# A change to a kernel

A Trainium2 kernel in raw Bass. Each change is traced through the code before it is run; then its result is given, and at the end why.

## The inputs

The reference program's inputs, by name, type and shape:

~~~text
x: float32 [8, 224, 512]
ctx_1024: float32 [8, 750, 512]
L0_attn_Wq: float32 [512, 512]
L0_attn_Wk: float32 [512, 512]
L0_attn_Wv: float32 [512, 512]
L0_attn_Wo: float32 [512, 512]
L0_attn_G1: float32 [512, 32]
L0_attn_G2: float32 [32, 512]
L0_attn_gamma: float32 [512]
L0_attn_beta: float32 [512]
L0_attn_theta: float32 [16, 1, 32]
L0_xattn_w_q: float32 [512, 512]
L0_xattn_w_kv: float32 [512, 1024]
L0_xattn_w_proj: float32 [512, 512]
L0_xattn_w_rel: float32 [1, 16]
L0_ffn_w_gate: float32 [2048, 512]
L0_ffn_w_up: float32 [2048, 512]
L0_ffn_w_down: float32 [512, 2048]
~~~

## The kernel

This version passes the check below. Parts that the changes do not touch are left out, as marked.

~~~python
import math
from contextlib import ExitStack
import concourse.bass as bass
from concourse import mybir
F32 = mybir.dt.float32
F32R = mybir.dt.float32r
BF16 = mybir.dt.bfloat16
I32 = mybir.dt.int32
ALU = mybir.AluOpType
ACT = mybir.ActivationFunctionType
AX = mybir.AxisListType
P = 128
D = 512
KT = D // P
HD = 32
HG = P // HD
NG = D // P
H = HG * NG
NT = 2
EPS = 1e-5
DMA = 16
MAGIC = 12582912.0
class BankUses:
    def __init__(self, start, order):
        self.start, self.order = start, order
    def after(self, name):
        return self.start + self.order.index(name) + 1
def wait_count(eng, sem, value):
    if not (isinstance(value, int) and value <= 0):
        eng.wait_ge(sem, value)
def wait_apart(eng, sem, value, passed):
    eng.wait_ge(sem, value)
    eng.sem_inc(passed, 1)
def products(nc, out, left, right, chunks, first=True, last=True):
    terms = [(i, j, c) for c in chunks for i, j in ((0, 0), (0, 1), (1, 0))]
    for n, (i, j, c) in enumerate(terms):
        ins = nc.tensor.matmul(out, left(i, c), right(j, c), start=first and n == 0,
                               stop=last and n == len(terms) - 1)
    return ins
def self_attention(nc, sems, x, Wq, Wk, Wv, Wo, G1, G2, gamma, beta, theta, x1, ffn_weights, w_abs):
    B, N, _ = x.shape
    T = N // NT
    FW = math.prod(ffn_weights[0].shape) // (B * P)
    TRI = N + T
    with ExitStack() as ctx:
        sb = lambda name, shape, dt=F32: ctx.enter_context(nc.sbuf_tensor("sa_" + name, shape, dt))
        ps = lambda name, shape: ctx.enter_context(nc.psum_tensor("sa_" + name, shape, F32))
        sem = lambda name: sems.enter_context(nc.semaphore("sa_" + name))
        ident = sb("ident", [P, P])
        ones = sb("ones", [P, P])
        mask = sb("mask", [T, TRI])
        rows = sb("rows", [P, 4 * NT, D])
        w_raw = rows[:].rearrange("p (a k) n -> p a k n", a=2)
        y, x_res, x_sum, o = (rows[0:T, NT * n:NT * (n + 1)] for n in range(4))
        w_hi = sb("w_hi", [P, 4, KT, D], F32R)
        w_lo = sb("w_lo", [P, 4, KT, D], F32R)
        g1_raw = sb("g1_raw", [P, KT, HD])
        g1 = sb("g1", [P, 2, KT, P], F32R)
        g2_raw = sb("g2_raw", [P, D])
        g2 = sb("g2", [P, D], F32R)
# ... lines 61 to 65 left out
        cs = sb("cs", [P, 2, NG, N])
        eps_half = sb("eps_half", [T, 2])
        x_raw = sb("x_raw", [T, NT, D])
        xn = sb("xn", [T, NT, D])
        x_st = sb("x_st", [T, NT, 6])
        x_mv = sb("x_mv", [T, NT, 2])
        x_ve = sb("x_ve", [T, NT])
        x_rs = sb("x_rs", [T, NT])
        xT_hi = sb("xT_hi", [P, KT, N], F32R)
        xT_lo = sb("xT_lo", [P, KT, N], F32R)
# ... lines 76 to 85 stand in the diff
        sg = sb("sg", [T, NT, D])
        y_st = sb("y_st", [T, NT, 6])
        y_mv = sb("y_mv", [T, NT, 2])
        y_ve = sb("y_ve", [T, NT])
# ... lines 90 to 99 stand in the diff
        w_split_hi, w_split_lo = sem("w_split_hi"), sem("w_split_lo")
        g_split = sem("g_split")
# ... lines 102 to 133 stand in the diff
            def load_x(b):
                if not (isinstance(b, int) and b == 0):
                    sp.wait_ge(xn_ready, NT * b)
                sp.dma_start(x_raw[:], x_rows[b]).then_inc(x_in, DMA)
            def load_residual(b):
                if not (isinstance(b, int) and b == 0):
# ... lines 140 to 142 left out
            def load_ffn_parts(b):
                if not (isinstance(b, int) and b == 0):
                    sp.wait_ge(fw_summed, 3 * b)
                for n, part in enumerate(fw_parts):
                    rows = part.shape[1] // P
                    sp.dma_start(fw[:, n].rearrange("p (a k) -> p a k", a=rows),
                                 part[b].rearrange("(p a) k -> p a k", a=rows)).then_inc(fw_in, DMA)
# ... lines 150 to 152 left out
            for n, w in enumerate((Wq, Wk, Wv, Wo)):
# ... lines 154 to 156 left out
                if n == 0:
                    sp.dma_start(g1_raw[:], G1.rearrange("(k p) n -> p k n", p=P)).then_inc(small_in, DMA)
                    for r in range(HG):
                        sp.dma_start(g2_raw[HD * r:HD * (r + 1), :], G2).then_inc(small_in, DMA)
# ... lines 161 to 163 left out
            with sp.Fori(0, B - 1) as b:
                load_x(b + 1)
                load_residual(b)
                load_ffn_parts(b)
            load_residual(B - 1)
            load_ffn_parts(B - 1)
        @block.gpsimd
        def _(pool):
# ... lines 172 to 181 stand in the diff
                nc.gpsimd.affine_select(out=mask[:, c:c + T], in_=mask[:, c:c + T], compare_op=ALU.is_ge, fill=0.0,
                                        base=0, pattern=[[1, T]], channel_multiplier=-1).then_inc(const_made, 1)
            def rstd(b, mv, ve, rs, ready, veps, done, eps=EPS):
                wait_apart(pool, ready, NT * (b + 1), pool_passed)
                nc.gpsimd.tensor_scalar(ve[:], mv[:, :, 1], eps, None, ALU.add).then_inc(veps, 1)
                pool.wait_ge(veps, b + 1)
                nc.gpsimd.tensor_tensor(rs[:], ve[:], eps_half[:], ALU.pow).then_inc(done, 1)
            def finish(b):
                pool.wait_ge(res_in, DMA * (b + 1))
                pool.wait_ge(o_ready, NT * b)
                for t in range(NT):
                    add = nc.gpsimd.tensor_tensor(x_sum[:, t], x_res[:, t], beta_b[:], ALU.add)
                add.then_inc(beta_added, 1)
                rstd(b, y_mv, y_ve, y_rs, y_meanvar, y_veps, y_rstd, 4 * EPS)
                pool.wait_ge(o_ready, NT * (b + 1))
                pool.dma_start(x1_rows[b], o).then_inc(stored, DMA)
            def add_sums(b):
                pool.wait_ge(fw_summed, 3 * (b + 1))
                wait_count(pool, fw_added, b)
# ... lines 201 to 260 stand in the diff
            act.wait_ge(table_step, 8)
# ... lines 262 to 284 stand in the diff
            def statistics(b):
                dve.wait_ge(x_in, DMA * (b + 1))
                for t in range(NT):
                    V.bn_stats(x_st[:, t], x_raw[:, t]).then_inc(x_stats, 1)
            def mean_and_variance(b):
                wait_apart(dve, x_stats, NT * (b + 1), dve_passed)
                for t in range(NT):
                    V.bn_aggr(x_mv[:, t], x_st[:, t]).then_inc(x_meanvar, 1)
            def normalise(b):
                dve.wait_ge(x_meanvar, NT * (b + 1))
                dve.wait_ge(x_rstd, b + 1)
# ... lines 296 to 338 stand in the diff
                for t in range(NT):
                    V.bn_aggr(y_mv[:, t], y_st[:, t]).then_inc(y_meanvar, 1)
                for t in range(NT):
                    dve.wait_ge(y_meanvar, NT * b + t + 1)
                    V.scalar_tensor_tensor(out=y[:, t], in0=y[:, t], scalar=y_mv[:, t, 0:1], in1=gamma_b[:],
                                           op0=ALU.subtract, op1=ALU.mult).then_inc(y_scaled, 1)
            def finish_output(b):
                dve.wait_ge(y_rstd, b + 1)
                dve.wait_ge(beta_added, b + 1)
                wait_count(dve, stored, DMA * b)
                for t in range(NT):
                    dve.wait_ge(y_scaled, NT * b + t + 1)
                    V.scalar_tensor_tensor(out=o[:, t], in0=y[:, t], scalar=y_rs[:, t:t + 1], in1=x_sum[:, t],
                                           op0=ALU.mult, op1=ALU.add).then_inc(o_ready, 1)
            def split_t(b):
# ... lines 354 to 363 stand in the diff
                for g in range(NG):
                    for c in range(2):
                        last = V.tensor_scalar(angle[:, c, g], pos[:], theta_c[:, g:g + 1], None, ALU.mult)
                last.then_inc(table_step, 1)
                dve.wait_ge(table_step, 2)
# ... lines 369 to 371 left out
                for c in range(2):
                    last = V.tensor_scalar(turns[:, c], angle[:, c], 1 / two_pi, 0.25 if c == 0 else 0.0, ALU.mult, ALU.add)
                last.then_inc(table_step, 1)
                dve.wait_ge(table_step, 3)
                V.tensor_scalar(turns[:], turns[:], MAGIC, -MAGIC, ALU.add, ALU.add).then_inc(table_step, 1)
                angle2, turns2 = (a[:].rearrange("p c g n -> p (c g n)") for a in (angle, turns))
                for n, part in enumerate((high, middle, two_pi - high - middle)):
                    dve.wait_ge(table_step, 4 + n)
                    V.scalar_tensor_tensor(out=angle2, in0=turns2, scalar=-part, in1=angle2, op0=ALU.mult,
                                           op1=ALU.add).then_inc(table_step, 1)
                dve.wait_ge(table_step, 7)
                LIMIT = 3.1415925
                V.tensor_scalar(angle[:, 0], angle[:, 0], math.pi / 2, LIMIT, ALU.add, ALU.min)
                V.tensor_scalar(angle[:, 1], angle[:, 1], -LIMIT, LIMIT, ALU.max, ALU.min).then_inc(table_step, 1)
            def split_weight(n):
                dve.wait_ge(w_split_hi, n + 1)
                V.tensor_tensor(w_lo[:, n], w_raw[:, n % 2], w_hi[:, n].bitcast(F32), ALU.subtract).then_inc(w_split_lo, 1)
            def split_gate_weights():
                dve.wait_ge(small_in, 7 * DMA)
                for k in range(KT):
                    wide = g1_raw[:, k].unsqueeze(1).broadcast_to([P, HG, HD])
                    V.tensor_copy(g1[:, 0, k].rearrange("p (r e) -> p r e", r=HG), wide)
                V.tensor_copy(g2[:], g2_raw[:]).then_inc(g_split, 1)
                dve.wait_ge(g_split, 1)
                for k in range(KT):
                    wide = g1_raw[:, k].unsqueeze(1).broadcast_to([P, HG, HD])
                    V.tensor_tensor(g1[:, 1, k].rearrange("p (r e) -> p r e", r=HG), wide,
                                    g1[:, 0, k].rearrange("p (r e) -> p r e", r=HG).bitcast(F32), ALU.subtract)
                for r in (2, 3):
# ... lines 401 to 573 stand in the diff
    T = N // NT
    KB = 125
    NK = S // KB
    SEG = S // 2 + 1
    OVER = 2 * SEG - S
    NB = NK // 2
    PARTS = 3 * HD
# ... lines 581 to 583 left out
    SCALE = HD ** -0.5
    DEN = 256
    LAST = NG - 1
    fill = {
        (0, 0): ["A:K2"], (0, 1): ["B:K2"], (0, 3): ["A:X", "B:X"],
        (1, 0): ["A:K3"], (1, 1): ["B:K3"], (1, 2): ["A:q0", "B:r0"], (1, 3): ["A:r1", "B:r2"], (1, 4): ["A:r3", "B:r4"],
        (2, 0): ["A:r5", "B:q1"], (2, 1): ["A:K0"], (2, 2): ["B:K0"], (2, 3): ["A:q2"],
        (3, 0): ["A:K1"], (3, 1): ["B:K1"], (3, 2): ["B:q3"],
    }
    values = ["A:V0", "B:V1", "A:V2", "B:V3", "A:V4", "B:V5"]
# ... lines 594 to 610 left out
    def before_loop():
        return {r: BankUses(0, o[0]) for r, o in order3.items()}
    def in_loop(b):
        return {r: BankUses(len(o[0]) + len(o[1]) * b, o[1]) for r, o in order3.items()}
    def after_loop():
        return {r: BankUses(len(o[0]) + len(o[1]) * (B - 1), o[2]) for r, o in order3.items()}
    with ExitStack() as ctx:
        sb = lambda name, shape, dt=F32: ctx.enter_context(nc.sbuf_tensor("xa_" + name, shape, dt))
        ps = lambda name, shape: ctx.enter_context(nc.psum_tensor("xa_" + name, shape, F32))
        sem = lambda name: sems.enter_context(nc.semaphore("xa_" + name))
        ident = sb("ident", [P, P])
        ones = sb("ones", [P, P])
        eps_half = sb("eps_half", [T, 2])
        w_hi = sb("w_hi", [P, 4, KT, D], F32R)
        w_lo = sb("w_lo", [P, 4, KT, D], F32R)
# ... lines 626 to 636 left out
        xn = sb("xn", [T, NT, D])
        x_st = sb("x_st", [T, NT, 6])
        x_mv = sb("x_mv", [T, NT, 2])
        x_ve = sb("x_ve", [T, NT])
        x_rs = sb("x_rs", [T, NT])
        xT_hi = sb("xT_hi", [P, KT, N], F32R)
        xT_lo = sb("xT_lo", [P, KT, N], F32R)
# ... lines 644 to 646 left out
        oT_hi = sb("oT_hi", [P, NG, N], F32R)
        oT_lo = sb("oT_lo", [P, NG, N], F32R)
# ... lines 649 to 656 left out
        psO = ps("psO", [P, 512])
        psR = ps("psR", [P, 2, 512])
        bank = {"A": psR[:, 0], "B": psR[:, 1]}
        w_in = [sem("w_in0"), sem("w_in1")]
        w_split_hi, w_split_lo = sem("w_split_hi"), sem("w_split_lo")
        const_made, wr_in, bias_step, rows_in = sem("const_made"), sem("wr_in"), sem("bias_step"), sem("rows_in")
        c_in, x_in, res_in, stored = sem("c_in"), sem("x_in"), sem("res_in"), sem("stored")
        x_stats, x_meanvar, x_veps, x_rstd, xn_ready = (sem(n) for n in ("x_stats", "x_meanvar", "x_veps", "x_rstd", "xn_ready"))
        dve_passed, pool_passed, sp_passed = sem("dve_passed"), sem("pool_passed"), sem("sp_passed")
        full = {r: sem("full_" + r) for r in "AB"}
        high = {r: sem("high_" + r) for r in "AB"}
        read = {r: sem("read_" + r) for r in "AB"}
# ... lines 669 to 674 left out
        den_ready, o_ready, oT_hi_ready, oT_ready = (sem(n) for n in ("den_ready", "o_ready", "oT_hi_ready", "oT_ready"))
# ... lines 676 to 684 left out
        def _(sp):
# ... lines 686 to 689 left out
            def pack_keys(b, g, u):
                n = NG * b + g
                for r in "AB":
                    wait_apart(sp, read[r], u[r].after(f"K{g}"), sp_passed)
# ... lines 694 to 699 left out
            def pack_queries(b, pair, u):
# ... lines 701 to 704 left out
                gs = slice(2 * pair, 2 * pair + 2)
# ... lines 706 to 746 left out
        def _(pool):
# ... lines 748 to 762 left out
            def rstd(b):
                wait_apart(pool, x_meanvar, NT * (b + 1), pool_passed)
                nc.gpsimd.tensor_scalar(x_ve[:], x_mv[:, :, 1], EPS, None, ALU.add).then_inc(x_veps, 1)
                pool.wait_ge(x_veps, b + 1)
                nc.gpsimd.tensor_tensor(x_rs[:], x_ve[:], eps_half[:], ALU.pow).then_inc(x_rstd, 1)
# ... lines 768 to 860 left out
        def _(dve):
# ... lines 862 to 865 left out
            def normalise(b):
# ... lines 867 to 877 left out
            def take(name, b, u, nb):
# ... lines 879 to 883 left out
                if what[0] == "K":
                    cols = slice(seg * SEG, (seg + 1) * SEG)
                    src, hi, lo = bank[r][:, 0:SEG], k_st[:, 0, cols], k_st[:, 1, cols]
                elif what[0] == "r":
                    cols = slice(int(number) * KB, (int(number) + 1) * KB)
                    src, hi, lo = bank[r][:, 0:KT * KB].rearrange("p (k n) -> p k n", k=KT), cT_hi[:, :, cols], cT_lo[:, :, cols]
                elif what[0] == "X":
                    ks = slice(2 * seg, 2 * seg + 2)
# ... lines 892 to 908 left out
            def divide(b, s):
# ... lines 910 to 914 left out
                half = P // 2
                V.tensor_tensor(o_f[0:half], psO[0:half, 0:N], den[half:P], ALU.mult)
                V.tensor_tensor(o_f[half:P], psO[half:P, 0:N], den[0:half], ALU.mult).then_inc(o_ready, 1)
            def slot(s, b, u, last):
                n = NG * b + s
                for j in range(HG):
                    items = maxima_at[j] if maxima_in(s, last) else ()
# ... lines 922 to 989 left out
        def _(pe):
            M = nc.tensor
# ... lines 992 to 1140 left out
def ternary_ffn(nc, sems, x2, w_gate, w_up, w_down, w_abs, out):
    rows = x2.shape[0] * x2.shape[1]
    TILES = rows // P
    I = w_gate.shape[0]
    CW = 512
    NC = I // CW
# ... lines 1147 to 1151 left out
    WP = WN // PARTS
    QMAX = 127.0
    TINY = 1e-5
    with ExitStack() as ctx:
        sb = lambda name, shape, dt=F32: ctx.enter_context(nc.sbuf_tensor("ff_" + name, shape, dt))
        ps = lambda name, shape, dt=F32: ctx.enter_context(nc.psum_tensor("ff_" + name, shape, dt))
        sem = lambda name: sems.enter_context(nc.semaphore("ff_" + name))
        ones = sb("ones", [P, P])
        ident = sb("ident", [P, P], BF16)
# ... lines 1161 to 1171 left out
        x_mv = sb("x_mv", [P, 2])
        x_ve = sb("x_ve", [P, 1])
        x_rs = sb("x_rs", [P, 1])
        xn = sb("xn", [P, D])
# ... lines 1176 to 1183 left out
        gate = sb("gate", [P, 2, CW])
# ... lines 1185 to 1200 left out
        const_made = sem("const_made")
# ... lines 1202 to 1206 left out
        x_stats, x_meanvar, x_veps, x_rstd, xn_ready = (sem(n) for n in ("x_stats", "x_meanvar", "x_veps", "x_rstd", "xn_ready"))
# ... lines 1208 to 1260 left out
            def rstd(i):
                wait_apart(pool, x_meanvar, i + 1, pool_passed)
                nc.gpsimd.tensor_scalar(x_ve[:], x_mv[:, 1:2], EPS, None, ALU.add).then_inc(x_veps, 1)
                pool.wait_ge(x_veps, i + 1)
                nc.gpsimd.tensor_tensor(x_rs[:], x_ve[:], eps_half[:], ALU.pow).then_inc(x_rstd, 1)
# ... lines 1266 to 1291 left out
            def silu(i, c):
                act.wait_ge(gu_full, NC * i + c + 1)
                if c == 0:
                    act.wait_ge(deq_ready, i + 1)
                if not (is_first(i) and c < 2):
                    act.wait_ge(h_ready, NC * i + c - 1)
                nc.scalar.activation(gate[:, c % 2], psG[:, c % 2], ACT.Silu, scale=deq[:, 0:1]).then_inc(gate_ready, 1)
# ... lines 1299 to 1346 left out
            def statistics(i):
                dve.wait_ge(x_in, DMA * (i + 1))
                V.bn_stats(x_st[:], x_raw[:]).then_inc(x_stats, 1)
                wait_apart(dve, x_stats, i + 1, dve_passed)
                V.bn_aggr(x_mv[:], x_st[:]).then_inc(x_meanvar, 1)
            def normalise(i):
                dve.wait_ge(x_meanvar, i + 1)
                dve.wait_ge(x_rstd, i + 1)
                V.tensor_scalar(xn[:], x_raw[:], x_mv[:, 0:1], x_rs[:], ALU.subtract, ALU.mult).then_inc(xn_ready, 1)
                dve.wait_ge(xn_ready, i + 1)
                V.tensor_reduce(x_big[:], xn[:], AX.X, ALU.max, apply_absolute_value=True).then_inc(x_big_ready, 1)
# ... lines 1358 to 1481 left out
            def turn_x(i):
                pe.wait_ge(xq_ready, i + 1)
                wait_count(pe, xq_T_ready, i)
                for k in range(KT):
                    last = M.transpose(psX[:, k * P:(k + 1) * P], xq[:, k * P:(k + 1) * P], ident[:])
                last.then_inc(xq_turned, 1)
# ... lines 1488 to 1538 left out
def decoder_layer(nc, x, context, Wq, Wk, Wv, Wo, G1, G2, gamma, beta, theta, w_q, w_kv, w_proj, w_rel,
                  w_gate, w_up, w_down, out):
    x1 = nc.dram_tensor("x1_dram", x.shape, F32, kind="Internal").ap()
    x2 = nc.dram_tensor("x2_dram", x.shape, F32, kind="Internal").ap()
# ... lines 1543 to 1568 left out
~~~

## The check

Each version is built for the chip and then run in the instruction-level simulator with its race detector on. The run must end, and the outputs must be finite and agree with the reference within bounds. A version can fail by a data race, a semaphore race, a deadlock, NaN or inf, wrong values, a read of memory that it has not written, or a refusal by the build. The simulator fills memory that was never written with NaN and refuses most reads of bytes that still belong to an earlier tile. The race detector takes semaphore waits and drains, with what follows from them, as order. Queue order serves between TensorE's matmuls and transposes, except in the row-tile case below; on another engine it does not order a compute instruction's write after an earlier compute instruction's read, whatever the distance. It also counts as data races, when nothing orders them, two engines on one PSUM bank and 32-partition quadrant, reads included; two matmuls from different row tiles of one tiling mode into one bank and quadrant; and two Pool instructions in which different Q7 cores both read or both write the same 16 partitions, the cores being counted from each operand's start partition. A wait on an engine's compute instruction covers its earlier compute instructions. Most reads of SBUF or PSUM bytes last written under another tensor's name are refused, padding included.

## Change 1, to the kernel above

~~~diff
--- before.py
+++ after.py
@@ -76,10 +76,10 @@
         sq = sb("sq", [P, 2, 2, N])
         angle = sb("angle", [P, 2, NG, N])
         turns = sb("turns", [P, 2, NG, N])
-        q_own = sb("q_own", [P, NG, 2, HG, N])
+        q_rot = sb("q_rot", [P, NG, 2, N])
         k_rot = sb("k_rot", [P, NG, 2, N])
         v = sb("v", [T, NT, D])
-        et = sb("et", [T, 4, TRI])
+        et = sb("et", [T, 2, HG, TRI])
         oT_hi = sb("oT_hi", [P, NG, N], F32R)
         oT_lo = sb("oT_lo", [P, NG, N], F32R)
         t4 = sb("t4", [P, N], F32R)
@@ -90,10 +90,10 @@
         y_rs = sb("y_rs", [T, NT])
         fw = sb("fw", [P, 3, FW])
         fw_sum = sb("fw_sum", [P, 3])
-        psA = ps("psA", [P, 2, 512])
-        psP = ps("psP", [P, 2, 512])
-        psE = ps("psE", [P, 2, 512])
-        psO = ps("psO", [P, 2, 512])
+        psR = ps("psR", [P, 3, 512])
+        psE = ps("psE", [P, HG, 512])
+        psO = ps("psO", [P, 512])
+        bank = {r: psR[:, n] for n, r in enumerate("ABC")}
         w_in = [sem("w_in0"), sem("w_in1")]
         small_in, theta_in = sem("small_in"), sem("theta_in")
         const_made = sem("const_made")
@@ -102,32 +102,40 @@
         table_step, table_sin = sem("table_step"), sem("table_sin")
         x_in, res_in = sem("x_in"), sem("res_in")
         x_stats, x_meanvar, x_veps, x_rstd, xn_ready = (sem(n) for n in ("x_stats", "x_meanvar", "x_veps", "x_rstd", "xn_ready"))
-        xT_hi_ready, xT_lo_ready = sem("xT_hi_ready"), sem("xT_lo_ready")
+        xT_hi_ready = sem("xT_hi_ready")
         sq_ready, rot_ready = sem("sq_ready"), sem("rot_ready")
         v_ready = sem("v_ready")
-        e_full, masked, et_free = sem("e_full"), sem("masked"), sem("et_free")
+        e_full, masked, attended = sem("e_full"), sem("masked"), sem("attended")
         oT_hi_ready, oT_lo_ready = sem("oT_hi_ready"), sem("oT_lo_ready")
-        t4_hi_ready, t4_lo_ready = sem("t4_hi_ready"), sem("t4_lo_ready")
-        sg_ready, y_gated, y_stats, y_meanvar, y_veps, y_rstd, y_scaled = (
-            sem(n) for n in ("sg_ready", "y_gated", "y_stats", "y_meanvar", "y_veps", "y_rstd", "y_scaled"))
+        t4_hi_ready = sem("t4_hi_ready")
+        y_stats, y_meanvar, y_veps, y_rstd, y_scaled = (
+            sem(n) for n in ("y_stats", "y_meanvar", "y_veps", "y_rstd", "y_scaled"))
         beta_added, o_ready, stored = sem("beta_added"), sem("o_ready"), sem("stored")
         dve_passed, pool_passed = sem("dve_passed"), sem("pool_passed")
         fw_in, fw_summed, fw_added = sem("fw_in"), sem("fw_summed"), sem("fw_added")
-        full = {r: sem("full_" + r) for r in ("A", "P0", "P1")}
-        order = {
-            "A": (["X", "V"], ["X", "V", "Y"], ["Y"]),
-            "P0": (["QK0", "QK2", "T"], ["QK0", "QK2", "G0", "T"], ["G0"]),
-            "P1": (["QK1", "QK3"], ["QK1", "QK3", "G1"], ["G1"]),
-        }
-        def before_loop():
-            return {r: BankUses(0, o3[0]) for r, o3 in order.items()}
-        def in_loop(b):
-            return {r: BankUses(len(o3[0]) + len(o3[1]) * b, o3[1]) for r, o3 in order.items()}
-        def after_loop():
-            return {r: BankUses(len(o3[0]) + len(o3[1]) * (B - 1), o3[2]) for r, o3 in order.items()}
+        full = {r: sem("full_" + r) for r in "ABC"}
+        read = {r: sem("read_" + r) for r in "ABC"}
+        place = {"Y0": "A", "Y1": "B", "X0": "C", "X1": "A", "G0": "B", "G1": "C",
+                 "QK0": "A", "QK1": "B", "QK2": "C", "V0": "A", "QK3": "B", "V1": "C", "T": "A"}
+        phases = (["X0", "X1", "QK0", "QK1", "QK2", "V0", "QK3", "V1", "T"],
+                  ["X0", "X1", "G0", "G1", "QK0", "QK1", "QK2", "V0", "QK3", "V1", "T"],
+                  ["Y0", "Y1", "X0", "X1", "G0", "G1", "QK0", "QK1", "QK2", "V0", "QK3", "V1", "T"],
+                  ["Y0", "Y1", "G0", "G1"],
+                  ["Y0", "Y1"])
+        order = {r: [[n for n in names if place[n] == r] for names in phases] for r in "ABC"}
+        def uses(phase, b=1):
+            def start(o):
+                before = sum(len(names) for names in o[:min(phase, 2)])
+                return before if phase < 2 else before + len(o[2]) * (b - 1) if phase == 2 else (
+                    before + len(o[2]) * (B - 2) + (len(o[3]) if phase == 4 else 0))
+            return {r: BankUses(start(o), o[phase]) for r, o in order.items()}
+        def filled(eng, name, u):
+            eng.wait_ge(full[place[name]], u[place[name]].after(name))
+        def taken(eng, name, u):
+            eng.wait_ge(read[place[name]], u[place[name]].after(name))
         x_rows = x.rearrange("b (t p) d -> b p t d", t=NT)
         x1_rows = x1.rearrange("b (t p) d -> b p t d", t=NT)
-        CONSTS = 9
+        CONSTS = 8
         block = ctx.enter_context(nc.Block())
         @block.sync
         def _(sp):
@@ -172,10 +180,9 @@
             nc.gpsimd.memset(ones[:], 1.0).then_inc(const_made, 1)
             nc.gpsimd.memset(mask[:], 1.0).then_inc(const_made, 1)
             nc.gpsimd.memset(eps_half[:], -0.5).then_inc(const_made, 1)
-            nc.gpsimd.memset(q_own[:], 0.0).then_inc(const_made, 1)
             nc.gpsimd.memset(w_abs, 0.0).then_inc(const_made, 1)
             nc.gpsimd.iota(pos_i[:], [[1, N]], base=0, channel_multiplier=0).then_inc(const_made, 1)
-            pool.wait_ge(const_made, 6)
+            pool.wait_ge(const_made, 5)
             nc.gpsimd.affine_select(out=ident[:], in_=ones[:], compare_op=ALU.is_equal, fill=0.0, base=0,
                                     pattern=[[1, P]], channel_multiplier=-1).then_inc(const_made, 1)
             for c in (0, N):
@@ -201,60 +208,84 @@
                 nc.gpsimd.tensor_tensor(w_abs, w_abs, fw_sum[:], ALU.add).then_inc(fw_added, 1)
             rstd(0, x_mv, x_ve, x_rs, x_meanvar, x_veps, x_rstd)
             pool.wait_ge(small_in, 7 * DMA)
-            with pool.Fori(0, B - 1) as b:
+            rstd(1, x_mv, x_ve, x_rs, x_meanvar, x_veps, x_rstd)
+            add_sums(0)
+            with pool.Fori(1, B - 1) as b:
                 rstd(b + 1, x_mv, x_ve, x_rs, x_meanvar, x_veps, x_rstd)
-                finish(b)
+                finish(b - 1)
                 add_sums(b)
+            finish(B - 2)
+            add_sums(B - 1)
             finish(B - 1)
-            add_sums(B - 1)
             pool.wait_ge(stored, B * DMA)
         @block.scalar
         def _(act):
             def split_weight(n):
                 act.wait_ge(w_in[n % 2], DMA * (n // 2 + 1))
                 nc.scalar.activation(w_hi[:, n], w_raw[:, n % 2], ACT.Copy).then_inc(w_split_hi, 1)
-            def turn_x(b, u):
-                act.wait_ge(full["A"], u["A"].after("X"))
+            def turn_x(half, b, u):
+                filled(act, f"X{half}", u)
                 if not (isinstance(b, int) and b == 0):
-                    act.wait_ge(full["P0"], u["P0"].after("QK0") - 1)
-                nc.scalar.activation(xT_hi[:].rearrange("p (a k) n -> p a (k n)", a=2), psA[:, :, 0:2 * N],
+                    act.wait_ge(full["A"], u["A"].after("X1") - 1)
+                    act.wait_ge(full["C"], u["C"].after("X0") - 1)
+                ks = slice(2 * half, 2 * half + 2)
+                nc.scalar.activation(xT_hi[:, ks], bank[place[f"X{half}"]][:, 0:2 * N].rearrange("p (k n) -> p k n", k=2),
                                      ACT.Copy).then_inc(xT_hi_ready, 1)
             def silu(g, b, u):
                 n = NG * b + g
-                r = f"P{g % 2}"
-                act.wait_ge(full[r], u[r].after(f"QK{g}"))
+                r = place[f"QK{g}"]
+                filled(act, f"QK{g}", u)
                 if not (isinstance(b, int) and b == 0 and g < 2):
                     act.wait_ge(rot_ready, n - 1)
-                nc.scalar.activation(sq[:, g % 2], psP[:, g % 2, 0:2 * N].rearrange("p (a n) -> p a n", a=2),
-                                     ACT.Silu).then_inc(sq_ready, 1)
-            def copy_v(b, u):
-                act.wait_ge(full["A"], u["A"].after("V"))
-                act.wait_ge(et_free, 4 + H * b)
-                nc.scalar.activation(v[:], psA[0:T, :, :], ACT.Copy).then_inc(v_ready, 1)
+                nc.scalar.activation(sq[:, g % 2], bank[r][:, 0:2 * N].rearrange("p (a n) -> p a n", a=2),
+                                     ACT.Silu).then_inc(read[r], 1)
+            def copy_v(t, b, u):
+                r = place[f"V{t}"]
+                filled(act, f"V{t}", u)
+                wait_count(act, attended, NG * b)
+                nc.scalar.activation(v[:, t], bank[r][0:T, :], ACT.Copy).then_inc(read[r], 1)
             def copy_t(b, u):
-                act.wait_ge(full["P0"], u["P0"].after("T"))
-                if not (isinstance(b, int) and b == 0):
-                    act.wait_ge(full["P1"], u["P1"].after("G1"))
-                nc.scalar.activation(t4[:], psP[:, 0, 0:N], ACT.Copy).then_inc(t4_hi_ready, 1)
-            def split_o(b):
-                act.wait_ge(et_free, 4 + H * (b + 1))
-                nc.scalar.activation(oT_hi[:].rearrange("p (a g) n -> p a (g n)", a=2), psO[:, :, 0:2 * N],
+                filled(act, "T", u)
+                nc.scalar.activation(t4[:], bank["A"][:, 0:N], ACT.Copy).then_inc(t4_hi_ready, 1)
+            def split_o(half, b):
+                act.wait_ge(attended, NG * b + 2 * half + 2)
+                gs = slice(2 * half, 2 * half + 2)
+                nc.scalar.activation(oT_hi[:, gs], psO[:, 0:2 * N].rearrange("p (g n) -> p g n", g=2),
                                      ACT.Copy).then_inc(oT_hi_ready, 1)
             def gate(b, u):
                 for t in range(NT):
-                    r = f"P{t}"
-                    act.wait_ge(full[r], u[r].after(f"G{t}"))
-                    act.wait_ge(y_gated, NT * b)
-                    nc.scalar.activation(sg[:, t], psP[0:T, t, :], ACT.Tanh, scale=0.5).then_inc(sg_ready, 1)
+                    r = place[f"G{t}"]
+                    filled(act, f"G{t}", u)
+                    if not (isinstance(b, int) and b == 0):
+                        taken(act, f"Y{t}", u)
+                    nc.scalar.activation(sg[:, t], bank[r][0:T, :], ACT.Tanh, scale=0.5).then_inc(read[r], 1)
             def sum_ffn_parts(b):
                 act.wait_ge(fw_in, 3 * DMA * (b + 1))
                 wait_count(act, fw_added, b)
                 for n in range(3):
                     nc.scalar.activation(fw[:, n], fw[:, n], ACT.Abs, accum_out=fw_sum[:, n:n + 1]).then_inc(fw_summed, 1)
-            u = before_loop()
+            def project_next(b, u):
+                for g in range(3):
+                    silu(g, b + 1, u)
+                copy_v(0, b + 1, u)
+                silu(3, b + 1, u)
+                copy_v(1, b + 1, u)
+                copy_t(b + 1, u)
+            def iteration(b, u, last=False):
+                split_o(0, b)
+                if not last:
+                    turn_x(0, b + 1, u)
+                    turn_x(1, b + 1, u)
+                gate(b, u)
+                split_o(1, b)
+                if not last:
+                    project_next(b, u)
+                sum_ffn_parts(b)
+            u = uses(0)
             split_weight(0)
             split_weight(1)
-            turn_x(0, u)
+            turn_x(0, 0, u)
+            turn_x(1, 0, u)
             split_weight(2)
             silu(0, 0, u)
             silu(1, 0, u)
@@ -262,23 +293,14 @@
             nc.scalar.activation(cs[:], angle[:], ACT.Sin).then_inc(table_sin, 1)
             split_weight(3)
             silu(2, 0, u)
+            copy_v(0, 0, u)
             silu(3, 0, u)
-            copy_v(0, u)
+            copy_v(1, 0, u)
             copy_t(0, u)
-            with act.Fori(0, B - 1) as b:
-                u = in_loop(b)
-                turn_x(b + 1, u)
-                for g in range(NG):
-                    silu(g, b + 1, u)
-                split_o(b)
-                copy_v(b + 1, u)
-                gate(b, u)
-                copy_t(b + 1, u)
-                sum_ffn_parts(b)
-            u = after_loop()
-            sum_ffn_parts(B - 1)
-            split_o(B - 1)
-            gate(B - 1, u)
+            iteration(0, uses(1))
+            with act.Fori(1, B - 1) as b:
+                iteration(b, uses(2, b))
+            iteration(B - 1, uses(3), True)
         @block.vector
         def _(dve):
             V = nc.vector
@@ -296,43 +318,39 @@
                 for t in range(NT):
                     V.tensor_scalar(xn[:, t], x_raw[:, t], x_mv[:, t, 0:1], x_rs[:, t:t + 1], ALU.subtract,
                                     ALU.mult).then_inc(xn_ready, 1)
-            def turn_x(b, u):
-                dve.wait_ge(xT_hi_ready, b + 1)
-                V.tensor_tensor(xT_lo[:].rearrange("p (a k) n -> p a (k n)", a=2), psA[:, :, 0:2 * N],
-                                xT_hi[:].rearrange("p (a k) n -> p a (k n)", a=2).bitcast(F32),
-                                ALU.subtract).then_inc(xT_lo_ready, 1)
-            def rotate(g, b):
-                dve.wait_ge(sq_ready, NG * b + g + 1)
+            def turn_x(half, b):
+                dve.wait_ge(xT_hi_ready, 2 * b + half + 1)
+                r = place[f"X{half}"]
+                ks = slice(2 * half, 2 * half + 2)
+                V.tensor_tensor(xT_lo[:, ks], bank[r][:, 0:2 * N].rearrange("p (k n) -> p k n", k=2),
+                                xT_hi[:, ks].bitcast(F32), ALU.subtract).then_inc(read[r], 1)
+            def rotate(g, b, u):
+                taken(dve, f"QK{g}", u)
                 if not (isinstance(b, int) and b == 0):
-                    dve.wait_ge(e_full, H * b - H + HG * (g + 1))
-                V.tensor_tensor(k_rot[:, g], sq[:, g % 2, 1].unsqueeze(1).broadcast_to([P, 2, N]), cs[:, :, g], ALU.mult)
-                for j in range(HG):
-                    own = slice(HD * j, HD * (j + 1))
-                    last = V.tensor_tensor(q_own[own, g, :, j], sq[own, g % 2, 0].unsqueeze(1).broadcast_to([HD, 2, N]),
-                                           cs[own, :, g], ALU.mult)
-                last.then_inc(rot_ready, 1)
-            def mask_energies(g, b, between=()):
-                for j in range(HG):
-                    h = HG * g + j
-                    dve.wait_ge(e_full, H * b + h + 1)
-                    dve.wait_ge(et_free, H * b + h + 1)
-                    V.tensor_tensor(et[:, j], psE[0:T, j % 2, 0:TRI], mask[:], ALU.mult).then_inc(masked, 1)
-                    if j < len(between):
-                        between[j]()
-            def split_o(b):
-                dve.wait_ge(oT_hi_ready, b + 1)
-                V.tensor_tensor(oT_lo[:].rearrange("p (a g) n -> p a (g n)", a=2), psO[:, :, 0:2 * N],
-                                oT_hi[:].rearrange("p (a g) n -> p a (g n)", a=2).bitcast(F32),
-                                ALU.subtract).then_inc(oT_lo_ready, 1)
-            def gate_output(b, u):
-                dve.wait_ge(full["A"], u["A"].after("Y"))
+                    dve.wait_ge(e_full, NG * b - NG + g + 1)
+                V.tensor_tensor(q_rot[:, g], sq[:, g % 2, 0].unsqueeze(1).broadcast_to([P, 2, N]), cs[:, :, g], ALU.mult)
+                V.tensor_tensor(k_rot[:, g], sq[:, g % 2, 1].unsqueeze(1).broadcast_to([P, 2, N]), cs[:, :, g],
+                                ALU.mult).then_inc(rot_ready, 1)
+            def mask_energies(g, b):
+                dve.wait_ge(e_full, NG * b + g + 1)
+                if not (isinstance(b, int) and b == 0 and g < 2):
+                    dve.wait_ge(attended, NG * b + g - 1)
+                V.tensor_tensor(et[:, g % 2], psE[0:T, :, 0:TRI], mask[:].unsqueeze(1).broadcast_to([T, HG, TRI]),
+                                ALU.mult).then_inc(masked, 1)
+            def split_o(half, b):
+                dve.wait_ge(oT_hi_ready, 2 * b + half + 1)
+                gs = slice(2 * half, 2 * half + 2)
+                V.tensor_tensor(oT_lo[:, gs], psO[:, 0:2 * N].rearrange("p (g n) -> p g n", g=2),
+                                oT_hi[:, gs].bitcast(F32), ALU.subtract).then_inc(oT_lo_ready, 1)
+            def gate_output(t, b, u, gated):
+                r = place[f"Y{t}"]
+                filled(dve, f"Y{t}", u)
+                taken(dve, f"G{t}", gated)
+                V.scalar_tensor_tensor(out=y[:, t], in0=sg[:, t], scalar=1.0, in1=bank[r][0:T, :], op0=ALU.add,
+                                       op1=ALU.mult).then_inc(read[r], 1)
+            def output_statistics(b, u):
                 for t in range(NT):
-                    dve.wait_ge(sg_ready, NT * b + t + 1)
-                    V.scalar_tensor_tensor(out=y[:, t], in0=sg[:, t], scalar=1.0, in1=psA[0:T, t, :], op0=ALU.add,
-                                           op1=ALU.mult).then_inc(y_gated, 1)
-            def output_statistics(b):
-                for t in range(NT):
-                    dve.wait_ge(y_gated, NT * b + t + 1)
+                    taken(dve, f"Y{t}", u)
                     V.bn_stats(y_st[:, t], y[:, t]).then_inc(y_stats, 1)
             def centre_output(b):
                 wait_apart(dve, y_stats, NT * (b + 1), dve_passed)
@@ -354,10 +372,10 @@
                 dve.wait_ge(t4_hi_ready, b + 1)
                 for r in (1, 3):
                     rows = slice(HD * r, HD * (r + 1))
-                    last = V.tensor_tensor(t4[rows, :], psP[rows, 0, 0:N], t4[rows, :].bitcast(F32), ALU.subtract)
-                last.then_inc(t4_lo_ready, 1)
+                    last = V.tensor_tensor(t4[rows, :], bank["A"][rows, 0:N], t4[rows, :].bitcast(F32), ALU.subtract)
+                last.then_inc(read["A"], 1)
             def make_tables():
-                dve.wait_ge(const_made, 6)
+                dve.wait_ge(const_made, 5)
                 dve.wait_ge(theta_in, DMA)
                 V.tensor_copy(pos[:], pos_i[:]).then_inc(table_step, 1)
                 dve.wait_ge(table_step, 1)
@@ -401,173 +419,182 @@
                     rows = slice(HD * r, HD * (r + 1))
                     last = V.tensor_tensor(g2[rows, :], g2_raw[rows, :], g2[rows, :].bitcast(F32), ALU.subtract)
                 last.then_inc(g_split, 1)
-            dve.sem_inc(masked, 2)
-            dve.sem_inc(et_free, 4)
-            u = before_loop()
+            def iteration(b, u, gated=None, last=False):
+                mask_energies(0, b)
+                if not last:
+                    statistics(b + 1)
+                    mean_and_variance(b + 1)
+                if gated is not None:
+                    gate_output(0, b - 1, u, gated)
+                mask_energies(1, b)
+                if not last:
+                    normalise(b + 1)
+                if gated is not None:
+                    gate_output(1, b - 1, u, gated)
+                mask_energies(2, b)
+                split_o(0, b)
+                if not last:
+                    turn_x(0, b + 1)
+                    turn_x(1, b + 1)
+                mask_energies(3, b)
+                if gated is not None:
+                    output_statistics(b - 1, u)
+                    centre_output(b - 1)
+                if not last:
+                    rotate(0, b + 1, u)
+                split_o(1, b)
+                if gated is not None:
+                    finish_output(b - 1)
+                if not last:
+                    for g in range(1, NG):
+                        rotate(g, b + 1, u)
+                    split_t(b + 1)
+            u = uses(0)
             statistics(0)
             mean_and_variance(0)
             normalise(0)
             split_weight(0)
             split_weight(1)
-            turn_x(0, u)
+            turn_x(0, 0)
+            turn_x(1, 0)
             split_weight(2)
             make_tables()
             split_gate_weights()
             dve.wait_ge(table_sin, 1)
             dve.wait_ge(const_made, CONSTS)
-            rotate(0, 0)
+            rotate(0, 0, u)
             split_weight(3)
-            rotate(1, 0)
-            rotate(2, 0)
-            rotate(3, 0)
+            rotate(1, 0, u)
+            rotate(2, 0, u)
+            rotate(3, 0, u)
             split_t(0)
-            mask_energies(0, 0)
-            with dve.Fori(0, B - 1) as b:
-                u = in_loop(b)
-                mask_energies(1, b, [lambda: statistics(b + 1), lambda: mean_and_variance(b + 1), lambda: normalise(b + 1)])
-                mask_energies(2, b, [lambda: turn_x(b + 1, u)])
-                mask_energies(3, b, [lambda: None, lambda: rotate(0, b + 1)])
-                rotate(1, b + 1)
-                split_o(b)
-                rotate(2, b + 1)
-                rotate(3, b + 1)
-                gate_output(b, u)
-                split_t(b + 1)
-                mask_energies(0, b + 1, [lambda: output_statistics(b), lambda: centre_output(b), lambda: finish_output(b)])
-            u = after_loop()
-            for g in range(1, NG):
-                mask_energies(g, B - 1)
-            split_o(B - 1)
-            gate_output(B - 1, u)
-            output_statistics(B - 1)
+            iteration(0, uses(1))
+            iteration(1, uses(2, 1), uses(1))
+            with dve.Fori(2, B - 1) as b:
+                iteration(b, uses(2, b), uses(2, b - 1))
+            iteration(B - 1, uses(3), uses(2, B - 2), True)
+            for t in range(NT):
+                gate_output(t, B - 1, uses(4), uses(3))
+            output_statistics(B - 1, uses(4))
             centre_output(B - 1)
             finish_output(B - 1)
         @block.tensor
         def _(pe):
             M = nc.tensor
-            def transpose_x(b, u):
+            def free(name, u):
+                wait_count(pe, read[place[name]], u[place[name]].after(name) - 1)
+                return bank[place[name]]
+            def done(last, name):
+                last.then_inc(full[place[name]], 1)
+            def transpose_x(half, b, u):
                 pe.wait_ge(xn_ready, NT * (b + 1))
-                use("X", b)
-                for k in range(KT):
+                out = free(f"X{half}", u)
+                for k in (0, 1):
                     for t in range(NT):
-                        c = (k % 2) * N + t * T
-                        last = M.transpose(psA[:, k // 2, c:c + T], xn[:, t, k * P:(k + 1) * P], ident[0:T, 0:T])
-                last.then_inc(full["A"], 1)
-            def use(name, b):
-                first = isinstance(b, int) and b == 0
-                if name == "X" and not first:
-                    pe.wait_ge(y_gated, NT * (b - 1))
-                elif name == "V":
-                    pe.wait_ge(xT_lo_ready, b + 1)
-                elif name == "QK0" and not first:
-                    pe.wait_ge(t4_lo_ready, b)
-                elif name == "QK1" and not first:
-                    pe.wait_ge(sg_ready, NT * (b - 1))
-                elif name in ("QK2", "QK3"):
-                    pe.wait_ge(sq_ready, NG * b + int(name[2]) - 1)
+                        c = k * N + t * T
+                        last = M.transpose(out[:, c:c + T], xn[:, t, (2 * half + k) * P:(2 * half + k + 1) * P], ident[0:T, 0:T])
+                done(last, f"X{half}")
             def project_qk(g, b, u):
+                out = free(f"QK{g}", u)
                 if g == 0:
-                    pe.wait_ge(xT_lo_ready, b + 1)
-                use(f"QK{g}", b)
+                    taken(pe, "X0", u)
+                    taken(pe, "X1", u)
                 for w in range(2):
-                    last = products(nc, psP[:, g % 2, w * N:(w + 1) * N],
+                    last = products(nc, out[:, w * N:(w + 1) * N],
                                     lambda i, k: (w_hi, w_lo)[i][:, w, k, g * P:(g + 1) * P],
                                     lambda i, k: (xT_hi, xT_lo)[i][:, k, :], range(KT))
-                last.then_inc(full[f"P{g % 2}"], 1)
-            def project_v(b, u):
-                use("V", b)
-                for t in range(NT):
-                    last = products(nc, psA[0:T, t, :], lambda i, k: (xT_hi, xT_lo)[i][:, k, t * T:(t + 1) * T],
-                                    lambda i, k: (w_hi, w_lo)[i][:, 2, k, :], range(KT))
-                last.then_inc(full["A"], 1)
+                done(last, f"QK{g}")
+            def project_v(t, b, u):
+                out = free(f"V{t}", u)
+                done(products(nc, out[0:T, :], lambda i, k: (xT_hi, xT_lo)[i][:, k, t * T:(t + 1) * T],
+                              lambda i, k: (w_hi, w_lo)[i][:, 2, k, :], range(KT)), f"V{t}")
             def project_t(b, u):
-                if not (isinstance(b, int) and b == 0):
-                    pe.wait_ge(sg_ready, NT * b)
-                else:
-                    pe.wait_ge(sq_ready, NG)
-                products(nc, psP[:, 0, 0:N], lambda i, k: g1[:, i, k, :],
-                         lambda i, k: (xT_hi, xT_lo)[i][:, k, :], range(KT)).then_inc(full["P0"], 1)
-            def energies(g, j, b):
-                h = HG * g + j
-                if j == 0:
-                    pe.wait_ge(rot_ready, NG * b + g + 1)
-                pe.wait_ge(masked, H * b + h + 1)
+                out = free("T", u)
+                done(products(nc, out[:, 0:N], lambda i, k: g1[:, i, k, :],
+                              lambda i, k: (xT_hi, xT_lo)[i][:, k, :], range(KT)), "T")
+            def energies(g, b):
+                pe.wait_ge(rot_ready, NG * b + g + 1)
+                wait_count(pe, masked, NG * b + g)
                 for t in range(NT):
                     cols = slice(0, N) if t == 0 else slice(N, TRI)
                     for c in range(2):
-                        last = M.matmul(psE[0:T, j % 2, cols], k_rot[:, g, c, t * T:(t + 1) * T],
-                                        q_own[:, g, c, j, t * T:N], start=c == 0, stop=c == 1)
+                        for j in range(HG):
+                            own = slice(HD * j, HD * (j + 1))
+                            last = M.matmul(psE[0:T, j, cols], k_rot[own, g, c, t * T:(t + 1) * T],
+                                            q_rot[own, g, c, t * T:N], start=c == 0, stop=c == 1)
                 last.then_inc(e_full, 1)
-            def attend(g, pair, b):
-                js = (2 * pair, 2 * pair + 1)
-                h = HG * g + js[1]
-                pe.wait_ge(masked, 2 + H * b + h + 1)
-                if g == 0 and pair == 0:
-                    pe.wait_ge(v_ready, b + 1)
-                    wait_count(pe, oT_lo_ready, b)
+            def attend(g, b, v_uses):
+                pe.wait_ge(masked, NG * b + g + 1)
+                if g == 0:
+                    taken(pe, "V0", v_uses)
+                    taken(pe, "V1", v_uses)
+                if g % 2 == 0:
+                    wait_count(pe, oT_lo_ready, 2 * b + g // 2)
                 cols = (g % 2) * N
                 for t in range(NT):
-                    for j in js:
+                    es = slice(0, N) if t == 0 else slice(N, TRI)
+                    for j in range(HG):
                         h = HG * g + j
-                        es = slice(0, N) if t == 0 else slice(N, TRI)
-                        last = M.matmul(psO[HD * j:HD * (j + 1), g // 2, cols + t * T:cols + N], v[:, t, h * HD:(h + 1) * HD],
-                                        et[:, j, es], start=t == 0, stop=t == NT - 1)
-                        if t == NT - 1:
-                            last.then_inc(et_free, 1)
-            def heads(g, b, between=None):
-                for j in range(HG):
-                    energies(g, j, b)
-                    if j == 1 and g > 0:
-                        attend(g - 1, 1, b)
-                    if j == 2:
-                        attend(g, 0, b)
-                if between is not None:
-                    between()
-                if g == NG - 1:
-                    attend(g, 1, b)
-            def gates(b, u):
-                if not (isinstance(b, int) and b == B - 1):
-                    pe.wait_ge(sq_ready, NG * (b + 2))
-                pe.wait_ge(t4_lo_ready, b + 1)
+                        last = M.matmul(psO[HD * j:HD * (j + 1), cols + t * T:cols + N], v[:, t, h * HD:(h + 1) * HD],
+                                        et[:, g % 2, j, es], start=t == 0, stop=t == NT - 1)
+                last.then_inc(attended, 1)
+            def gates(b, u, t_uses):
+                taken(pe, "T", t_uses)
                 for t in range(NT):
-                    M.matmul(psP[0:T, t, :], t4[:, t * T:(t + 1) * T], g2[:], start=True,
-                             stop=True).then_inc(full[f"P{t}"], 1)
-            def project_o(b, u):
-                pe.wait_ge(oT_lo_ready, b + 1)
-                if not (isinstance(b, int) and b == B - 1):
-                    pe.wait_ge(v_ready, b + 2)
-                for t in range(NT):
-                    last = products(nc, psA[0:T, t, :], lambda i, k: (oT_hi, oT_lo)[i][:, k, t * T:(t + 1) * T],
-                                    lambda i, k: (w_hi, w_lo)[i][:, 3, k, :], range(KT))
-                last.then_inc(full["A"], 1)
+                    out = free(f"G{t}", u)
+                    done(M.matmul(out[0:T, :], t4[:, t * T:(t + 1) * T], g2[:], start=True, stop=True), f"G{t}")
+            def project_o(t, b, u):
+                out = free(f"Y{t}", u)
+                pe.wait_ge(oT_lo_ready, 2 * (b + 1))
+                done(products(nc, out[0:T, :], lambda i, k: (oT_hi, oT_lo)[i][:, k, t * T:(t + 1) * T],
+                              lambda i, k: (w_hi, w_lo)[i][:, 3, k, :], range(KT)), f"Y{t}")
+            def iteration(b, u, earlier, first=False, last=False):
+                energies(0, b)
+                if not first:
+                    project_o(0, b - 1, u)
+                energies(1, b)
+                attend(0, b, earlier)
+                if not first:
+                    project_o(1, b - 1, u)
+                energies(2, b)
+                attend(1, b, earlier)
+                if not last:
+                    transpose_x(0, b + 1, u)
+                    transpose_x(1, b + 1, u)
+                gates(b, u, earlier)
+                energies(3, b)
+                attend(2, b, earlier)
+                if not last:
+                    project_qk(0, b + 1, u)
+                attend(3, b, earlier)
+                if not last:
+                    project_qk(1, b + 1, u)
+                    project_qk(2, b + 1, u)
+                    project_v(0, b + 1, u)
+                    project_qk(3, b + 1, u)
+                    project_v(1, b + 1, u)
+                    project_t(b + 1, u)
             pe.wait_ge(const_made, CONSTS)
-            u = before_loop()
-            transpose_x(0, u)
+            u = uses(0)
+            transpose_x(0, 0, u)
+            transpose_x(1, 0, u)
             pe.wait_ge(w_split_lo, 2)
-            for g in range(NG):
+            for g in range(3):
                 project_qk(g, 0, u)
             pe.wait_ge(w_split_lo, 3)
-            project_v(0, u)
+            project_v(0, 0, u)
+            project_qk(3, 0, u)
+            project_v(1, 0, u)
             pe.wait_ge(g_split, 2)
             project_t(0, u)
+            iteration(0, uses(1), uses(0), first=True)
             pe.wait_ge(w_split_lo, 4)
-            with pe.Fori(0, B - 1) as b:
-                u = in_loop(b)
-                heads(0, b)
-                heads(1, b, lambda: transpose_x(b + 1, u))
-                heads(2, b, lambda: project_qk(0, b + 1, u))
-                heads(3, b, lambda: project_qk(1, b + 1, u))
-                project_qk(2, b + 1, u)
-                project_qk(3, b + 1, u)
-                project_v(b + 1, u)
-                gates(b, u)
-                project_o(b, u)
-                project_t(b + 1, u)
-            u = after_loop()
-            for g in range(NG):
-                heads(g, B - 1)
-            gates(B - 1, u)
-            project_o(B - 1, u)
+            iteration(1, uses(2, 1), uses(1))
+            with pe.Fori(2, B - 1) as b:
+                iteration(b, uses(2, b), uses(2, b - 1))
+            iteration(B - 1, uses(3), uses(2, B - 2), last=True)
+            for t in range(NT):
+                project_o(t, B - 1, uses(4))
 def cross_attention(nc, sems, x1, ctx_rows, w_q, w_kv, w_proj, w_rel, x2):
     B, N, _ = x1.shape
     S = ctx_rows.shape[1]
~~~

### Trace

1. Hunks in order.
- SBUF: `q_own` becomes `q_rot [P, NG, 2, N]`; `et` becomes `[T, 2, HG, TRI]`.
- PSUM: `psR` 3 banks (A, B, C), `psE` 4 banks, `psO` 1 bank.
- Semaphores: `attended` and `read[r]` are new; `v_ready`, `sq_ready` stay declared; `xT_lo_ready`, `t4_lo_ready`, `sg_ready`, `y_gated`, `et_free` go; `place`, `phases`, `uses`; `CONSTS = 8`.
- Pool: the `q_own` memset goes; the wait becomes 5; `finish` runs one batch later.
- ScalarE: halves for `turn_x`, `copy_v`, `split_o`; new `iteration`.
- VectorE: `rotate`, `mask_energies`, `split_o`, `gate_output`, `split_t` rewritten; the two `sem_inc` go.
- TensorE: `free`/`done`; energies in four row tiles; `attend` per group; `project_o` one batch later.

2. Space and constants. PSUM is 3 + 4 + 1 = 8 banks, all there are. `q_rot` holds 8N floats against 32N; `et` grows from 4·TRI to 8·TRI, that is by 6N, so SBUF shrinks. The printed Pool lines give ones, mask, eps_half, w_abs, iota = 5, then three selects = 8, matching the wait of 5 and `CONSTS = 8`.

3. Bank orders. A: phase 0 X1, QK0, V0, T (1 to 4); phase 1 the same (5 to 8); phase 2 Y0, X1, QK0, V0, T (9 to 13 for b=1). B: phase 0 QK1, QK3 (1, 2); phase 1 G0, QK1, QK3 (3 to 5); phase 2 Y1, G0, QK1, QK3 (6 to 9). C: phase 0 X0, QK2, V1 (1 to 3); phase 1 X0, G1, QK2, V1 (4 to 7); phase 2 the same (8 to 11). TensorE's `iteration` issues Y0, Y1, X0, X1, G0, G1, QK0, QK1, QK2, V0, QK3, V1, T, the list's order. Phase 3 starts after B−2 phase-2 trips, which loop 1 to B−2 supplies.

4. Is `read[r]` raised once per use, in order? X and T by VectorE after ScalarE's copy (`xT_hi_ready`, `t4_hi_ready`), QK, V, G by ScalarE, Y by VectorE. Each fill starts with `free`, which waits `after(name) - 1`, so increment n+1 follows fill n+1, which follows increment n. The count is therefore unambiguous although two engines raise it.

5. Energies. Head j contracts over partitions 32j to 32j+31 of `k_rot` and `q_rot`, and writes `psE[0:T, j, cols]`, a bank per row tile, so no two row tiles share a bank. In each bank t=0 runs c=0 (start) and c=1 before t=1 starts, so the second `start` clears bits of a finished group only. The Trainium skill, "TensorE: Matmul & The Clock Gate", lists 0/32/64/96 as tile positions, which covers j=3. `masked >= NG*b+g` covers the previous read of all four banks; `e_full >= n+1` covers the fill.

6. `attend` and `psO`. Groups g and g+1 fill columns 0:N and N:2N; column tiles j write separate quadrants. `split_o(half)` waits `attended >= NG*b+2*half+2`. attend(2,b) waits `oT_lo_ready >= 2b+1`, attend(0,b) waits 2b: both readers are finished. Slot `et[:, g % 2]` is rewritten after `attended >= n-1`, the attend two groups back. ScalarE's `split_o(0,b)` overwrites `oT_hi[:, 0:2]`: project_o(1,b−1) precedes attend(1,b) on TensorE, so that wait covers it.

7. Deadlock at the start of iteration 0? energies(0,0) needs rotate(0,0), done in the prologue. transpose_x(0,1) needs `xn_ready >= 4`: VectorE's normalise(1) follows mask(1,0) and Pool's rstd(1). attend(2,0) needs split_o(0,0), which on VectorE follows mask(2,0), whose `attended >= 1` is already met. QK1 on B waits for G0's read by ScalarE's `gate`, placed before `project_next`. No cycle appears.

8. Trip b=1. project_o(0,0) waits read A 8 (split_t(1), end of VectorE's iteration 0) and `oT_lo_ready >= 2`. X1 waits read A 9, gate_output(0,0), which needs G0 of phase 1, long done. G0 waits read B 6, gate_output(1,0), issued before mask(2,1). Each wait is met by earlier work.

9. `sg` reuse. gate(b) waits `taken(act, Y{t}, u)`, and Y{t} in `uses(2,b)` is gate_output(t,b−1), the previous reader of `sg[:, t]`. For b=B−1, phase 3 holds Y0 and Y1 too. `taken(dve, G{t}, gated)` orders the read.

10. `xT_hi` overwrite. turn_x for b+1 follows `filled(X0)`, which on TensorE comes after T(b) and all projections. VectorE's earlier read of `xT_hi` precedes QK0(b) through `taken(pe, "X0"/"X1")`. Ordered by the fill.

11. `copy_t` lost its wait on G1. T(b+1) is issued after gates(b), the readers of `t4`, so `filled(act, "T")` covers them; VectorE's split_t(b) precedes gates(b) by `taken(pe, "T", t_uses)`.

12. `v` and `q_rot`. copy_v(t,b+1) waits `attended >= NG*(b+1)`, all attends of b. rotate(g,b+1) waits `e_full >= NG*b+g+1`, energies(g,b), and silu's `rot_ready >= n-1` frees `sq[:, g % 2]`. The `q_rot` write is covered by the later `k_rot` write's increment; every byte is written, so the memset is not missed.

13. `y` reuse on VectorE, now shifted. finish_output(b−2) reads `y` in iteration b−1; gate_output(0,b−1) writes `y[:, 0]` early in iteration b. Is that write ordered after the read? It waits for Y0 filled, after read A of split_t(b), a VectorE instruction issued after finish_output(b−2) in iteration b−1; a wait on it covers the earlier ones. For the tail, Y0 of phase 4 waits read A of gate_output(0,B−2) only, issued before finish_output(B−2); it also waits `oT_lo_ready >= 2B`, split_o(1,B−1).

14. Order in VectorE's last iteration: output_statistics(B−2), centre_output(B−2), `split_o(1, b)`, then `finish_output(b - 1)`; rotates and `split_t` are skipped. So split_o(1,B−1) comes before finish_output(B−2). The tail's gate_output(0,B−1) waits `full["A"]` (project_o(0,B−1), chain ending at split_o(1,B−1)) and read B for G0 (ScalarE's gate(B−1), chain ending at gate_output(1,B−2) and turn-era work). Neither reaches finish_output(B−2), whose `in0=y[:, t]` reads the bytes that `out=y[:, t]` then rewrites. `o_ready` is waited by Pool only in printed lines, and VectorE waits on nothing from Pool between the two. Queue order does not order a write after a read on VectorE: this pair is a race on `y[:, 0]`, and again on `y[:, 1]`.

15. Remaining places. `y` aliases `w_raw[:, 0]` through `rows`; first written after project_o(0,0), behind `w_split_lo >= 4`. `x_st` for b+1 follows mask(0,b), whose `e_full` chain reaches rotate(0,b), later than mean_and_variance(b). Pool's finish(b−1) before add_sums(b) waits on residual loads whose waits stand in lines 140 to 142, left out. load_ffn_parts(b) needs `fw_summed >= 3b`, and sum_ffn_parts(b) needs `fw_added >= b`, from add_sums(b−1), which follows only finish(b−2).

16. Weighing. The loop trips are ordered and free of cycles in the printed lines. The write of `y` in the tail against the read in finish_output(B−2) has no wait path on any schedule, and nothing found comes earlier. A builder refusal of the row tile at 96 or a stall through the unseen residual waits is possible but unsupported. The expected outcome is a data race near the end of the run.

Verdict before the run: it fails with a data race (chance of passing: 10 in 100).

### Result

The version failed with a data race.

~~~text
RaceCondition: Single-core race (core 0)
WRITE(sa_rows) without proper synchronization with prior op READ(sa_rows) which is DVE instruction #293, but this WRITE is only synchronized with DVE instructions through #292.
Prior Instruction I-783 : DVE TensorScalarPtr wait:S[sa_y_scaled]>=13 out=[dt.float32@sa_rows_set+3072:[[4096, 112], [1, 512]]] in=[dt.float32@sa_rows_set:[[4096, 112], [1, 512]], dt.float32@sa_y_rs_set:[[2, 112], [1, 1]], dt.float32@sa_rows_set+2048:[[4096, 112], [1, 512]]] op0=AluOpType.mult reverse0=False op1=AluOpType.add reverse1=False apply_transpose=False is_tensor_scalar_addr=False is_scalar_tensor_tensor=True is_tensor_tensor_scan=False negate_second_output=False  update:S[sa_o_ready]++1
Current Instruction I-788 : DVE TensorScalarPtr wait:S[sa_read_B]>=31 out=[dt.float32@sa_rows_set:[[4096, 112], [1, 512]]] in=[dt.float32@sa_sg_set:[[1024, 112], [1, 512]], 1, dt.float32@sa_psR_set:[[1536, 112], [1, 512]]] op0=AluOpType.add reverse0=False op1=AluOpType.mult reverse1=False apply_transpose=False is_tensor_scalar_addr=False is_scalar_tensor_tensor=True is_tensor_tensor_scan=False negate_second_output=False  update:S[sa_read_A]++1
~~~

## Trying a fix

Step 14 found this. DVE #293 is finish_output(6), the B−2 trip with B=8, reading `y[:, 0]` after `y_scaled` 13; `sa_read_B>=31` belongs to the tail's gate_output(0,B−1). Synchronization reaches only #292. VectorE must wait for `o_ready` before rewriting either half of `y`.

~~~diff
--- before.py
+++ after.py
@@ -474,4 +474,5 @@
                 iteration(b, uses(2, b), uses(2, b - 1))
             iteration(B - 1, uses(3), uses(2, B - 2), True)
+            dve.wait_ge(o_ready, NT * (B - 1))
             for t in range(NT):
                 gate_output(t, B - 1, uses(4), uses(3))
~~~

Through finish_output(B-2), `o_ready` reaches exactly NT * (B - 1), 14 here, so the wait covers both reads of `y`. Its later increments are VectorE's own and follow the wait. No deadlock arises: finish_output(B-2) is already issued and needs only Pool's finish(B-2) and earlier stores. No memory is added. The remaining risk is a second fault in the tail or in the left-out parts that the first one hid. Chance of passing: 88 in 100.

The patched version passed the check.

The run confirms that a wait for 14 `o_ready` increments clears the reported pair. The patched version was not run on a chip. It cures the fault by ordering both `finish_output(B-2)` instructions before the tail's first `gate_output`. Calling `finish_output(b - 1)` before `split_o(1, b)` would let `project_o`'s `oT_lo_ready` wait reach the reads again. That version was not run, and whether it stays free of a deadlock rests in part on the left-out waits of `load_residual`. The forecast's "needs only Pool's finish(B-2) and earlier stores" is false: `finish_output` also waits for `y_scaled`, from `centre_output`.

## Why change 1 failed

The deciding rule is the check's: queue order on VectorE does not order a write after an earlier read. Before the change, `finish_output` of the previous batch preceded `split_o`, so `project_o`'s `oT_lo_ready` wait protected these lines.

Harm on a chip is not settled and looks unlikely. The Trainium skill, "VectorE: DVE Perf Modes", measures stale same-engine reads after writes, which is a different pair.

The trace in hindsight. The forecast of a data race was right, and by the real cause. Steps 13 and 14 decided it. The twin on `y[:, 1]` follows from the code but was not reported; the patched version's wait covers it.

Step 15 is false in "follows only finish(b−2)": `rstd(b)` also precedes `add_sums(b−1)` in that Pool trip. Step 15 also rested on the left-out waits of `load_residual`.

The patched version keeps the row tile at partition 96 and those waits, so step 16's doubts about a build refusal and a stall are settled for the build and the simulator.

To carry over. When a software pipeline is shifted and its last iteration drops work, retrace each reused buffer for that iteration and the tail. A write after a read on one engine other than TensorE that was ordered through a later instruction's increment is left unordered where that instruction is skipped, no other wait reaches the read and no drain stands between the two.
